# A change to a kernel

A Trainium2 kernel in raw Bass. Each change is traced through the code before it is run; then its result is given, and at the end why.

## The inputs

From the reference program:

~~~python
kernel_name = 'mk_adaln_ffn_d1_seqx_r8_f2ea4c'
~~~

The reference program's inputs, by name, type and shape:

~~~text
x: float32 [32, 32, 256]
itok_B_0_6: int32 [32]
L0_cond_W: float32 [256, 256]
L0_cond_A: float32 [8, 16, 256]
L0_cond_Bm: float32 [8, 256, 16]
L0_cond_scalings: float32 [8]
L0_ffn_w_gate: float32 [8, 256]
L0_ffn_w1: float32 [8, 704, 256]
L0_ffn_w2: float32 [8, 256, 704]
L0_ffn_w3: float32 [8, 704, 256]
~~~

## The kernel

This version passes the check below. Parts that the changes do not touch are left out, as marked.

~~~python
from contextlib import ExitStack
import concourse.bass as bass
from concourse import mybir
P = 128
TOKENS = 1024
DIM = 256
KC = DIM // P
HALF = 512
HALVES = TOKENS // HALF
BATCH, SEQ = 32, 32
ADAPTERS, RANK = 8, 16
EXPERTS = 8
HIDDEN = 704
FULL = HIDDEN // P
TAIL = HIDDEN - FULL * P
TILES = TOKENS // P
PAIRS = EXPERTS // 2
TOP = 2
IN_HALF = TILES // HALVES
ITEM_COLS = 2 * KC * P
TAILS_AT = FULL * ITEM_COLS
DOWN_AT = TAILS_AT + KC * 2 * TAIL
W_COLS = DOWN_AT + FULL * DIM
STACK_AT = W_COLS
HI_COLS = W_COLS + DIM
SLOT_COLS = HI_COLS + W_COLS
RING = 4
RING_SHIFT = 2
PIECES = [slice(0, 2 * ITEM_COLS), slice(2 * ITEM_COLS, DOWN_AT), slice(DOWN_AT, W_COLS)]
HI_PIECES = [PIECES[0], PIECES[1], slice(DOWN_AT, HI_COLS)]
RAW_LOADS = [16, 16, 48]
PK_A = 0
PK_W = PK_A + KC * P
PK_B = PK_W + KC * DIM
PK_G = PK_B + DIM
PK_S = PK_G + KC * EXPERTS
PK_COLS = PK_S + 1
SLOTS = (TOP * TOKENS + EXPERTS * (P - 1)) // P
STEPS = 3
ITEMS = SLOTS * STEPS
WIDTH = [4 * P, 4 * P, 3 * P]
UNITS = [2 * P, 2 * P, P + TAIL]
CHOICES = TOP * TILES
SELECTED = 1
GU_BANKS = 4
HBUFS = 3
WARM_UP = 11
DIRECT = 2
SENT = SLOTS - DIRECT
PER_WORD = 6
WORDS = (SLOTS + 1) // PER_WORD
BITS = 4
LATE_SLOTS = (1,)
CLEAR = SLOTS - HI_COLS // DIM
FETCHED = {2: (CLEAR, 9), 3: (9, 12), 4: (12, 18), 5: (18, 20), 6: (20, 21), 7: (21, SLOTS)}
PACE = 44
SHARES_AT = ITEMS - 22
SHARE_PARTS = 6
SHARES_BEHIND = 12
STAGED = 1
STAGED_LOW = 3
Q_IN = 128.0
LUT_MIN = -128.0
EXP_POLY = [1.2659316303564871e-11, 9.735014572243017e-09, 6.169693278934574e-06,
            0.0031588352285325527, 1.2130615711212158, 310.5437927246094, 39749.59375]
KEY_OFFSET = 8.0 * (1 - LUT_MIN / 2)
ROUND_SIGNED = 1.5 * 2.0 ** 23
ROUND_POSITIVE = 2.0 ** 23
ALU = mybir.AluOpType
ACT = mybir.ActivationFunctionType
F32 = mybir.dt.float32
F32R = mybir.dt.float32r
F16 = mybir.dt.float16
U16 = mybir.dt.uint16
I32 = mybir.dt.int32
U32 = mybir.dt.uint32
AX_X = mybir.AxisListType.X
def moe_kernel(nc, x_dram, pack_dram, idx_dram, w_dram, wtail_dram, comb_dram, out_dram):
    c_dram = nc.dram_tensor("cond_rows", (TOKENS, DIM), F32, kind="Internal").ap()
    y_dram = nc.dram_tensor("expert_rows", (TOP * TOKENS + SLOTS * P, DIM), F32, kind="Internal").ap()
    share_dram = nc.dram_tensor("shares", (P * TOP * TILES, 1), F32, kind="Internal").ap()
    with ExitStack() as ctx:
        def sb(name, shape, dt=F32):
            return ctx.enter_context(nc.sbuf_tensor(name, shape, dt))
        def ps(name):
            return ctx.enter_context(nc.psum_tensor(name, [P, HALF], F32))
        def sem(name):
            return ctx.enter_context(nc.semaphore(name))
        zeros = sb("zeros", [P, P], F32R)
        ident = sb("ident", [P, P])
        before = sb("before", [P, P], F16)
        ones = sb("ones", [P, P], F16)
        iota_r = sb("iota_r", [P, P, CHOICES], U16)
        iota_s = sb("iota_s", [P, SLOTS + 1, CHOICES], U16)
        token_id = sb("token_id", [P, CHOICES], F16)
        spare_row = sb("spare_row", [P, SLOTS + 1])
        slot_no = sb("slot_no", [1, SLOTS + 1, EXPERTS])
        tie = sb("tie", [P, TILES * EXPERTS])
        lower = sb("lower", [P, EXPERTS, EXPERTS])
        row_no = sb("row_no", [P, P])
        rt = sb("rt", [P, 5, TILES * EXPERTS])
        rs = sb("rs", [P, 4, TILES])
        picked = sb("picked", [P, TILES + 1, EXPERTS], F16)
        mask = sb("mask", [P, TOP, TILES * EXPERTS])
        masked = sb("masked", [P, TOP, TILES * EXPERTS])
        filled = sb("filled", [P, EXPERTS])
        based = sb("based", [P, EXPERTS, EXPERTS])
        base_of = sb("base_of", [P, EXPERTS])
        first_pos = sb("first_pos", [P, TILES])
        ends = sb("ends", [P, EXPERTS])
        ends_i = sb("ends_i", [P, EXPERTS], I32)
        at_slot = sb("at_slot", [1, SLOTS + 1, EXPERTS])
        slot_f = sb("slot_f", [1, SLOTS + 1])
        slot_w = sb("slot_w", [1, SLOTS + 1])
        words_f = sb("words_f", [1, WORDS])
        words = sb("words", [1, WORDS], I32)
        digits = sb("digits", [1, SLOTS + 1])
        pos = sb("pos", [P, CHOICES], U16)
        row_of = sb("row_of", [P, CHOICES], U16)
        slot_of = sb("slot_of", [P, CHOICES], U16)
        hot_r = sb("hot_r", [P, P, CHOICES], F16)
        hot_s = sb("hot_s", [P, SLOTS + 1, CHOICES], F16)
        tok_s = sb("tok_s", [P, SLOTS + 1, CHOICES], F16)
        src_i = sb("src_i", [P, SLOTS + 1], U32)
        code = sb("code", [P, SLOTS + 1])
        second = sb("second", [P, SLOTS + 1])
        token = sb("token", [P, SLOTS + 1])
        spare = sb("spare", [P, SLOTS + 1])
        dst_i = sb("dst_i", [P, SLOTS + 1], U32)
        weight = sb("weight", [P, CHOICES])
        weight_sum = sb("weight_sum", [P, TILES])
        share_at = sb("share_at", [P, DIRECT], U32)
        share = sb("share", [P, DIRECT])
        place = sb("place", [P, DIRECT])
        idx = sb("idx", [P, BATCH], I32)
# ... lines 136 to 146 left out
        raw_low_tail = sb("raw_low_tail", [P, DIM])
        raw = sb("raw", [P, HI_COLS])
        stage = rows[:, SLOTS - HI_COLS // DIM:, :].rearrange("p s d -> p (s d)")
        with ExitStack() as early:
            def sb_early(name, shape, dt=F32):
                return early.enter_context(nc.sbuf_tensor(name, shape, dt))
            x = sb_early("x", [P, KC, TOKENS])
            x_hi = sb_early("x_hi", [P, KC, TOKENS], F32R)
            x_lo = sb_early("x_lo", [P, KC, TOKENS], F32R)
            pack = sb_early("pack", [P, PK_COLS])
            pk_hi = sb_early("pk_hi", [P, PK_G], F32R)
            pk_lo = sb_early("pk_lo", [P, PK_G], F32R)
            xa = [sb_early(f"xa{i}", [P, HALF]) for i in range(HALVES)]
            c_rows = sb_early("c_rows", [P, TILES, DIM])
            w_t = sb_early("w_t", [P, KC, KC, P])
            b_t = sb_early("b_t", [P, KC, P])
            xa_hi = [sb_early(f"xa_hi{i}", [P, HALF], F32R) for i in range(HALVES)]
            xa_lo = [sb_early(f"xa_lo{i}", [P, HALF], F32R) for i in range(HALVES)]
            g_both = sb_early("g_both", [P, KC + 1, P], F32R)
            logits = sb_early("logits", [P, TOKENS])
        with ExitStack() as under:
            at_low = ((STAGED_LOW + RING_SHIFT) % RING) * SLOT_COLS + HI_COLS
            under.enter_context(nc.sbuf_tensor("under_raw_low", [P, at_low], F32))
            raw_low = under.enter_context(nc.sbuf_tensor("raw_low", [P, W_COLS], F32))
        w_all = sb("w_all", [P, RING * SLOT_COLS], F32R)
        y_back = rows[:, 0:TOP * TILES, :].rearrange("p (k t) d -> p k t d", k=TOP)
        picks = logits[:, :].rearrange("p (t r) -> p t r", r=P)
        x_back = raw[:, 0:KC * TOKENS].rearrange("p (c t) -> p c t", c=KC)
        out_sb = raw[:, KC * TOKENS:2 * KC * TOKENS].rearrange("p (c t) -> p c t", c=KC)
        here = ((EXPERTS // 2 + RING_SHIFT) % RING) * SLOT_COLS
        hot_out = w_all[:, here:here + DIRECT * TOKENS].rearrange("p (l t) -> p l t", l=DIRECT)
        here += DIRECT * TOKENS
        y_hi = w_all[:, here:here + DIRECT * DIM].rearrange("p (l d) -> p l d", l=DIRECT)
        here += DIRECT * DIM
        y_lo = w_all[:, here:here + DIRECT * DIM].rearrange("p (l d) -> p l d", l=DIRECT)
        tokens = iota_r[:, 0:TOKENS // CHOICES, :].rearrange("p a b -> p (a b)")
        gu = [ps(f"gu{i}") for i in range(GU_BANKS)]
        ht = [ps(f"ht{i}") for i in range(2)]
        ya = ps("ya")
        xt = ps("xt")
        x_in = [sem(f"x_in{i}") for i in range(3)]
        pack_a_in = sem("pack_a_in")
        pack_in = sem("pack_in")
        idx_in = sem("idx_in")
        raw_in = [sem(f"raw_in{k}") for k in range(len(PIECES))]
        pool_step = sem("pool_step")
        zeros_ready = sem("zeros_ready")
        consts_ready = sem("consts_ready")
        pk_hi_ready = sem("pk_hi_ready")
        pk_lo_ready = sem("pk_lo_ready")
        x_hi_ready = sem("x_hi_ready")
        x_lo_ready = sem("x_lo_ready")
        xa_done = sem("xa_done")
        xa_masked = sem("xa_masked")
        xa_hi_ready = sem("xa_hi_ready")
        xa_lo_ready = sem("xa_lo_ready")
        turned = sem("turned")
        turned_out = sem("turned_out")
        g_done = sem("g_done")
        g_hi_ready = sem("g_hi_ready")
        g_lo_ready = sem("g_lo_ready")
        logits_made = sem("logits_made")
        logits_out = sem("logits_out")
        logits_done = sem("logits_done")
        c_done = sem("c_done")
        c_out = sem("c_out")
        c_stored = sem("c_stored")
        dve_step = sem("dve_step")
        picked_ready = sem("picked_ready")
        ranks_done = sem("ranks_done")
        hot_ready = sem("hot_ready")
        picks_ready = sem("picks_ready")
        src_done = sem("src_done")
        src_ready = sem("src_ready")
        dst_ready = sem("dst_ready")
        slots_ready = sem("slots_ready")
        rows_in = [sem(f"rows_in{s}") for s in range(SLOTS)]
        whi_ready = sem("whi_ready")
        stage_in = [sem(f"stage_in{k}") for k in range(len(PIECES))]
        raw_low_in = [sem(f"raw_low_in{k}") for k in range(len(PIECES))]
        raw_free = [sem(f"raw_free{k}") for k in range(len(PIECES) - 1)]
        second_ready = sem("second_ready")
        w_ready = sem("w_ready")
        whi_step = sem("whi_step")
        ring_free = sem("ring_free")
        xt_done = sem("xt_done")
        xs_hi_ready = sem("xs_hi_ready")
        xs_lo_ready = sem("xs_lo_ready")
        gu_done = sem("gu_done")
        silu_done = sem("silu_done")
        hid_done = sem("hid_done")
        ht_done = sem("ht_done")
        h_hi_ready = sem("h_hi_ready")
        h_lo_ready = sem("h_lo_ready")
        down_done = sem("down_done")
        y_out = sem("y_out")
        scattered = sem("scattered")
        x_back_in = sem("x_back_in")
        y_in = [sem(f"y_in{i}") for i in range(HALVES)]
        y1_scaled = sem("y1_scaled")
        mixed = sem("mixed")
        weight_ready = sem("weight_ready")
        rows_zeroed = sem("rows_zeroed")
        share_out = sem("share_out")
        share_at_ready = sem("share_at_ready")
        share_in = sem("share_in")
        places_ready = sem("places_ready")
        y_hi_ready = sem("y_hi_ready")
        joined = sem("joined")
        out_ready = sem("out_ready")
        out_stored = sem("out_stored")
        def tok_of(h):
            return slice(h * HALF, (h + 1) * HALF)
        def as_f32(ap):
            return ap.bitcast(F32)
        def ring_at(e):
            return ((e + RING_SHIFT) % RING) * SLOT_COLS
        def hi_part(e, cols):
            return w_all[:, ring_at(e) + cols.start:ring_at(e) + cols.stop]
        def lo_part(e, cols):
            return w_all[:, ring_at(e) + HI_COLS + cols.start:ring_at(e) + HI_COLS + cols.stop]
        def stack_part(e, part):
            return w_all[part, ring_at(e) + STACK_AT:ring_at(e) + STACK_AT + DIM]
        def from_raw(e):
            return stage if e == STAGED else raw_low if e == STAGED_LOW else raw
        def raw_tail(e, part=slice(0, P)):
            return raw_low_tail[part, :] if e == STAGED_LOW else from_raw(e)[part, W_COLS:HI_COLS]
        def landed_of(e):
            return stage_in if e == STAGED else raw_low_in if e == STAGED_LOW else raw_in
        def in_raw_before(e):
            return 0 if e == STAGED + 1 else STAGED_LOW - 1 if e == STAGED_LOW + 1 else e - 1
        def turn_of(e):
            return 0 if e in (STAGED, STAGED_LOW) else e - (e > STAGED) - (e > STAGED_LOW)
        def turned_at(s):
            return 2 if s + 1 in LATE_SLOTS else 1
        LOW_HALF = slice(0, TAIL)
        def step_of(i):
            return i // STEPS, i % STEPS
        c_bank = [gu[t // 2][:, (t % 2) * DIM:(t % 2 + 1) * DIM] for t in range(TILES)]
        g_at = ya[:, 256:256 + (KC + 1) * EXPERTS]
        logits_at = [ya[:, :], xt[:, :]]
        turned_logits = ht[0][:, 0:2 * TILES * EXPERTS]
        ranks = ht[0]
        rank_cols = TILES * EXPERTS
        block = ctx.enter_context(nc.Block())
        @block.sync
        def _(sp):
            for kc in range(KC):
                sp.dma_start(x[:, kc, 0:HALF], x_dram[:, kc, 0:HALF]).then_inc(x_in[kc], 16)
            sp.dma_start(x[:, :, HALF:], x_dram[:, :, HALF:]).then_inc(x_in[2], 16)
            def raw_weights(e):
                landed = landed_of(e)
                for k, cols in enumerate(PIECES):
                    if turn_of(e) and k < 2:
                        sp.wait_ge(raw_free[k], turn_of(e))
                    elif turn_of(e):
                        sp.wait_ge(w_ready, in_raw_before(e) + 1)
                    if e == STAGED + 1 and k == 1:
                        sp.wait_ge(rows_in[1], 16)
                    sp.dma_start(from_raw(e)[:, cols], w_dram[e, :, cols]).then_inc(landed[k], 16)
                for half in range(2):
                    sp.dma_start(raw_tail(e, slice(half * TAIL, (half + 1) * TAIL)),
                                 wtail_dram[e // 2, (e % 2) * TAIL:(e % 2 + 1) * TAIL, :]).then_inc(landed[2], 16)
# ... lines 310 to 314 left out
            sp.wait_ge(zeros_ready, 1)
            sp.wait_ge(w_ready, STAGED + 1)
            sp.dma_start(y_dram[0:TOP * TOKENS, :].rearrange("(p r) (h d) -> p (r h) d", p=P, h=KC),
                         as_f32(zeros[:, :]).unsqueeze(1).broadcast_to(
                             [P, TOP * TILES * KC, P])).then_inc(rows_zeroed, 16)
            for e in range(4, EXPERTS):
                raw_weights(e)
            sp.wait_ge(w_ready, EXPERTS)
            sp.dma_start(x_back, x_dram[:, :, :]).then_inc(x_back_in, 16)
            sp.wait_ge(scattered, 16 * SENT)
            back = y_dram[0:TOP * TOKENS, :].rearrange("(k h p t) d -> k h p t d", k=TOP, h=HALVES, p=P)
            for h in range(HALVES):
                for k in range(TOP):
                    sp.dma_start(y_back[:, k, h * IN_HALF:(h + 1) * IN_HALF, :], back[k, h]).then_inc(y_in[h], 16)
            for b in range(KC * HALVES):
                sp.wait_ge(out_ready, b + 1)
                h, c = b // KC, b % KC
                sp.dma_start(out_dram[:, c, tok_of(h)], out_sb[:, c, tok_of(h)]).then_inc(out_stored, 16)
            sp.wait_ge(out_stored, 16 * KC * HALVES)
        @block.gpsimd
        def _(pool):
            nc.gpsimd.memset(as_f32(zeros[:, :]), 0.0).then_inc(zeros_ready, 1)
            nc.gpsimd.memset(as_f32(g_both[:, :, :]), 0.0).then_inc(zeros_ready, 1)
            nc.gpsimd.memset(ident[:, :], 0.0).then_inc(pool_step, 1)
            nc.gpsimd.memset(before[:, :], 1.0).then_inc(pool_step, 1)
            nc.gpsimd.memset(lower[:, :, :], float(P)).then_inc(pool_step, 1)
            nc.gpsimd.iota(adapter_i[:, :], [[0, 1]], base=0, channel_multiplier=1)
            pool.wait_ge(pool_step, 3)
            nc.gpsimd.affine_select(out=ident[:, :], in_=ident[:, :], compare_op=ALU.not_equal, fill=1.0, base=0,
                                    pattern=[[-1, P]], channel_multiplier=1).then_inc(consts_ready, 1)
            nc.gpsimd.affine_select(out=before[:, :], in_=before[:, :], compare_op=ALU.is_gt, fill=0.0, base=0,
                                    pattern=[[1, P]], channel_multiplier=-1)
            nc.gpsimd.affine_select(out=lower[:, :, :], in_=lower[:, :, :], compare_op=ALU.is_gt, fill=0.0, base=0,
                                    pattern=[[1, EXPERTS], [-1, EXPERTS]], channel_multiplier=0)
            nc.gpsimd.memset(ones[:, :], 1.0)
            for e in range(EXPERTS):
                nc.gpsimd.memset(tie[:, :].rearrange("p (t e) -> p t e", e=EXPERTS)[:, :, e:e + 1],
                                 KEY_OFFSET + EXPERTS - 1 - e)
            nc.gpsimd.iota(iota_r[:, :, :], [[1, P], [0, CHOICES]], base=0, channel_multiplier=0,
                           allow_small_or_imprecise_dtypes=True)
            nc.gpsimd.iota(iota_s[:, :, :], [[1, SLOTS + 1], [0, CHOICES]], base=0, channel_multiplier=0,
                           allow_small_or_imprecise_dtypes=True)
            nc.gpsimd.iota(row_no[:, :], [[1, P]], base=1, channel_multiplier=0,
                           allow_small_or_imprecise_dtypes=True)
            nc.gpsimd.iota(token_id[:, :], [[TOKENS, TOP], [HALF, HALVES], [1, IN_HALF]], base=1,
                           channel_multiplier=IN_HALF,
                           allow_small_or_imprecise_dtypes=True)
            nc.gpsimd.iota(spare_row[:, :], [[P, SLOTS + 1]], base=TOP * TOKENS + 1, channel_multiplier=1,
                           allow_small_or_imprecise_dtypes=True)
            for i in range(PER_WORD):
                nc.gpsimd.memset(digits[:, :].rearrange("p (w i) -> p w i", i=PER_WORD)[:, :, i:i + 1],
                                 float(1 << (BITS * i)))
            nc.gpsimd.iota(slot_no[:, :, :], [[1, SLOTS + 1], [0, EXPERTS]], base=0, channel_multiplier=0,
                           allow_small_or_imprecise_dtypes=True).then_inc(consts_ready, 1)
            def gather(s):
                nc.gpsimd.indirect_dma_start(
                    out=rows[:, s, :], out_offset=None, in_=c_dram[:, :],
                    in_offset=bass.IndirectOffsetOnAxis(ap=src_i[:, s:s + 1], axis=0)).then_inc(rows_in[s], 16)
            def low(e, k):
                cols = PIECES[k]
                return nc.gpsimd.tensor_tensor(lo_part(e, cols), from_raw(e)[:, cols], as_f32(hi_part(e, cols)),
                                               ALU.subtract)
            def tail_low(e):
                stack = stack_part(e, LOW_HALF)
                return nc.gpsimd.tensor_tensor(stack, raw_tail(e, LOW_HALF), as_f32(stack), ALU.subtract)
            pool.wait_ge(src_ready, 1)
            pool.wait_ge(c_stored, 16 * (TILES // 2))
            for s in range(1, CLEAR):
                gather(s)
            def scatter(s):
                pool.wait_ge(dst_ready, 1)
                pool.wait_ge(rows_zeroed, 16)
                pool.wait_ge(y_out, s + 1)
                nc.gpsimd.indirect_dma_start(
                    out=y_dram[:, :], out_offset=bass.IndirectOffsetOnAxis(ap=dst_i[:, s:s + 1], axis=0),
                    in_=rows[:, s, :], in_offset=None).then_inc(scattered, 16)
            def fetch(e, n):
                if FETCHED[e][0] + n < FETCHED[e][1]:
                    gather(FETCHED[e][0] + n)
            pool.wait_ge(w_ready, 2)
            for e in (2, 3):
                for k in range(len(PIECES)):
                    pool.wait_ge(whi_ready, len(PIECES) * e + k + 1)
                    ins = low(e, k)
                    if k < 2 and from_raw(e) is raw:
                        ins.then_inc(raw_free[k], 1)
                    if k < 2:
                        fetch(e, k)
                tail_low(e).then_inc(w_ready, 1)
                fetch(e, 2)
            steps = 0
            for e in range(RING, EXPERTS):
                pool.wait_ge(slots_ready, 1)
                last = nc.gpsimd.value_load(ends_i[0:1, e - RING:e - RING + 1], min_val=1, max_val=SLOTS)
                pool.wait_ge(down_done, last * STEPS)
                pool.sem_inc(ring_free, 1)
                pool.wait_ge(ring_free, e - RING + 1)
                def high(k):
                    pool.wait_ge(raw_in[k], RAW_LOADS[k] * (turn_of(e) + 1))
                    nc.gpsimd.tensor_copy(hi_part(e, HI_PIECES[k]), raw[:, HI_PIECES[k]]).then_inc(whi_step, 1)
                high(0)
                fetch(e, 0)
                for k in range(len(PIECES)):
                    if k < 2:
                        high(k + 1)
                        fetch(e, 1 + 2 * k)
                    steps += 1
                    pool.wait_ge(whi_step, steps)
                    ins = low(e, k)
                    if k < 2:
                        ins.then_inc(raw_free[k], 1)
                        fetch(e, 2 + 2 * k)
                tail_low(e).then_inc(w_ready, 1)
                fetch(e, 5)
            nc.gpsimd.iota(tokens, [[HALF, HALVES], [1, IN_HALF], [IN_HALF, P]], base=0, channel_multiplier=0,
                           allow_small_or_imprecise_dtypes=True).then_inc(pool_step, 1)
            for s in range(SENT):
                pool.wait_ge(hid_done, s + PACE)
                scatter(s)
                if s == SHARES_BEHIND:
                    pool.wait_ge(share_at_ready, 1)
                    pool.wait_ge(share_out, 16 * TOP)
                    for l in range(DIRECT):
                        nc.gpsimd.indirect_dma_start(
                            out=share[:, l:l + 1], out_offset=None, in_=share_dram[:, :],
                            in_offset=bass.IndirectOffsetOnAxis(ap=share_at[:, l:l + 1], axis=0)).then_inc(share_in, 16)
            pool.wait_ge(pool_step, 4)
            for l in range(DIRECT):
                nc.gpsimd.tensor_scalar(hot_out[:, l, :], tokens, place[:, l:l + 1], None,
                                        ALU.is_equal).then_inc(places_ready, 1)
        @block.scalar
        def _(act):
            act.dma_start(pack[:, 0:PK_W], pack_dram[:, 0:PK_W]).then_inc(pack_a_in, 16)
            act.dma_start(pack[:, PK_W:], pack_dram[:, PK_W:]).then_inc(pack_in, 16)
            act.dma_start(idx[:, :], idx_dram[:, :]).then_inc(idx_in, 16)
            nc.scalar.preload_act_table(ACT.Silu)
            def copy(out, in_):
                return nc.scalar.activation(out, in_, ACT.Copy)
            def expert_hi(e, k):
                act.wait_ge(landed_of(e)[k], RAW_LOADS[k] * (turn_of(e) + 1))
                if k == 2 and e == STAGED_LOW:
                    copy(hi_part(e, PIECES[k]), from_raw(e)[:, PIECES[k]])
                    copy(stack_part(e, slice(0, P)), raw_tail(e)).then_inc(whi_ready, 1)
                else:
                    copy(hi_part(e, HI_PIECES[k]), from_raw(e)[:, HI_PIECES[k]]).then_inc(whi_ready, 1)
            def c_copy(b):
                act.wait_ge(c_done, b + 1)
                copy(c_rows[:, 2 * b:2 * b + 2, :].rearrange("p t d -> p (t d)"), gu[b][:, :]).then_inc(c_out, 1)
                act.wait_ge(c_out, b + 1)
                h, at = 2 * b // IN_HALF, 2 * b % IN_HALF
                act.dma_start(c_dram.rearrange("(h p t) d -> p h t d", h=HALVES, p=P)[:, h, at:at + 2, :],
                              c_rows[:, 2 * b:2 * b + 2, :]).then_inc(c_stored, 16)
            act.wait_ge(pack_a_in, 16)
            copy(pk_hi[:, 0:PK_W], pack[:, 0:PK_W]).then_inc(pk_hi_ready, 1)
            for kc in range(KC):
                act.wait_ge(x_in[kc], 16)
                copy(x_hi[:, kc, 0:HALF], x[:, kc, 0:HALF]).then_inc(x_hi_ready, 1)
            act.wait_ge(x_in[2], 16)
            copy(x_hi[:, :, HALF:], x[:, :, HALF:]).then_inc(x_hi_ready, 1)
            act.wait_ge(turned, 1)
            copy(w_t[:, :, :, :].rearrange("p a b c -> p (a b c)"), xt[:, :]).then_inc(turned_out, 1)
            act.wait_ge(turned, 2)
            copy(b_t[:, :, :].rearrange("p a b -> p (a b)"), gu[3][:, 0:DIM]).then_inc(turned_out, 1)
            act.wait_ge(xa_masked, 1)
            copy(xa_hi[0][:, :], xa[0][:, :]).then_inc(xa_hi_ready, 1)
            expert_hi(0, 0)
            act.wait_ge(g_done, 1)
            act.wait_ge(zeros_ready, 2)
            copy(g_both[:, :, 0:EXPERTS], g_at.rearrange("p (c e) -> p c e", e=EXPERTS)).then_inc(g_hi_ready, 1)
            act.wait_ge(xa_masked, 2)
# ... lines 485 to 499 left out
            def silu(i):
                s, j = step_of(i)
                act.wait_ge(gu_done, i + 1)
                bank = gu[i % GU_BANKS]
                if j < 2:
                    nc.scalar.activation(sg[i % 2][:, :].rearrange("p (a b) -> p a b", b=P),
                                         bank[:, :].rearrange("p (a k b) -> p a k b", k=2, b=P)[:, :, 0, :],
                                         ACT.Silu).then_inc(silu_done, 1)
                else:
                    nc.scalar.activation(sg[i % 2][:, 0:P], bank[:, 0:P], ACT.Silu)
                    nc.scalar.activation(sg[i % 2][:, P:P + TAIL], bank[:, 2 * P:2 * P + TAIL],
                                         ACT.Silu).then_inc(silu_done, 1)
            def slot_hi(s):
                act.wait_ge(xt_done, s + 1)
                copy(xs_hi[s % 2][:, :], xt[:, 0:DIM]).then_inc(xs_hi_ready, 1)
            def hidden_hi(i):
                act.wait_ge(ht_done, i + 1)
                copy(h_hi[i % HBUFS][:, :], ht[i % 2][:, 0:2 * P]).then_inc(h_hi_ready, 1)
            def scale_first(b):
                act.wait_ge(y_in[2 * b // IN_HALF], 16 * TOP)
                for t in (2 * b, 2 * b + 1):
                    nc.scalar.activation(y_back[:, 0, t, :], y_back[:, 0, t, :], ACT.Copy,
                                         scale=weight[:, t:t + 1]).then_inc(y1_scaled, 1)
            def direct_hi(s):
                act.wait_ge(down_done, STEPS * (s + 1))
                act.wait_ge(share_in, 16 * DIRECT)
                nc.scalar.activation(y_hi[:, s - SENT, :], ya[:, 0:DIM], ACT.Copy,
                                     scale=share[:, s - SENT:s - SENT + 1]).then_inc(y_hi_ready, 1)
            slot_hi(0)
            for i in range(ITEMS + 1):
                s, j = step_of(i)
                if i < ITEMS:
                    silu(i)
                if j == turned_at(s) and s + 1 < SLOTS:
                    slot_hi(s + 1)
                if i == ITEMS:
# ... lines 536 to 545 left out
                if i == SHARES_AT + SHARE_PARTS:
                    act.wait_ge(weight_ready, 1)
                    for k in range(TOP):
# ... lines 549 to 551 left out
                        ).then_inc(share_out, 16)
                if j == 1 and SENT <= s - 1:
                    direct_hi(s - 1)
            scale_first(2)
# ... lines 556 to 558 left out
        def _(dve):
            steps = [0]
            def chain(ins):
                steps[0] += 1
                ins.then_inc(dve_step, 1)
                dve.wait_ge(dve_step, steps[0])
            def beside(ins):
                steps[0] += 1
                ins.then_inc(dve_step, 1)
            def pk_lo_part(cols, count):
                dve.wait_ge(pk_hi_ready, count)
                nc.vector.tensor_tensor(pk_lo[:, cols], pack[:, cols], as_f32(pk_hi[:, cols]),
                                        ALU.subtract).then_inc(pk_lo_ready, 1)
            def x_lo_part(kc, tok, count):
                dve.wait_ge(x_hi_ready, count)
                nc.vector.tensor_tensor(x_lo[:, kc, tok], x[:, kc, tok], as_f32(x_hi[:, kc, tok]),
                                        ALU.subtract).then_inc(x_lo_ready, 1)
            nb = HALF // SEQ
            def mask_part(h):
                dve.wait_ge(xa_done, h + 1)
                nc.vector.tensor_tensor(
                    xa[h][:, :].rearrange("p (b s) -> p b s", s=SEQ),
                    ht[h][:, :].rearrange("p (b s) -> p b s", s=SEQ),
                    adapter_mask[:, h * nb:(h + 1) * nb].unsqueeze(2).broadcast_to([P, nb, SEQ]),
                    ALU.mult).then_inc(xa_masked, 1)
            def xa_lo_part(h):
                dve.wait_ge(xa_hi_ready, h + 1)
                nc.vector.tensor_tensor(xa_lo[h][:, :], xa[h][:, :], as_f32(xa_hi[h][:, :]),
                                        ALU.subtract).then_inc(xa_lo_ready, 1)
            def first_lo(half):
                cols = slice(half * ITEM_COLS, (half + 1) * ITEM_COLS)
                dve.wait_ge(whi_ready, 1)
                return nc.vector.tensor_tensor(lo_part(0, cols), raw[:, cols], as_f32(hi_part(0, cols)), ALU.subtract)
            pk_lo_part(slice(0, PK_W), 1)
            for kc in range(KC):
# ... lines 594 to 613 left out
            def full(i):
                return rt[:, i, :]
            def by_tile(ap):
                return ap.rearrange("p (t e) -> p t e", e=EXPERTS)
            def spread(i):
                return rs[:, i, :].unsqueeze(2).broadcast_to([P, TILES, EXPERTS])
# ... lines 620 to 684 left out
            def tokens_of_rows():
                dve.wait_ge(src_done, 1)
                chain(nc.vector.tensor_copy(code[:, :], ht[1][:, 0:SLOTS + 1]))
                chain(nc.vector.tensor_scalar(second[:, :], code[:, :], TOKENS + 0.5, float(TOKENS),
                                              ALU.is_gt, ALU.mult))
                chain(nc.vector.scalar_tensor_tensor(token[:, :], code[:, :], 1.0, second[:, :],
                                                     ALU.max, ALU.subtract))
                nc.vector.tensor_scalar(src_i[:, :], token[:, :], 1.0, None, ALU.subtract).then_inc(src_ready, 1)
            def destinations():
                chain(nc.vector.scalar_tensor_tensor(spare[:, :], code[:, :], 0.0, spare_row[:, :],
                                                     ALU.is_equal, ALU.mult))
                nc.vector.scalar_tensor_tensor(dst_i[:, :], code[:, :], 1.0, spare[:, :],
                                               ALU.subtract, ALU.add).then_inc(dst_ready, 1)
                last = slice(SENT, SLOTS)
                beside(nc.vector.scalar_tensor_tensor(place[:, :], code[:, last], 1.0, second[:, last],
                                                      ALU.subtract, ALU.subtract))
                nc.vector.tensor_scalar(share_at[:, :], code[:, last], 1.0, 1.0,
                                        ALU.max, ALU.subtract).then_inc(share_at_ready, 1)
            def expert_lo(e, k):
                cols = PIECES[k]
                dve.wait_ge(whi_ready, len(PIECES) * e + k + 1)
                return nc.vector.tensor_tensor(lo_part(e, cols), from_raw(e)[:, cols], as_f32(hi_part(e, cols)),
                                               ALU.subtract)
            parts = [slice(0, 512), slice(512, 1024), slice(1024, 1536), slice(1536, 2048), slice(2048, DOWN_AT)]
            def second_lo(n):
                dve.wait_ge(whi_ready, len(PIECES) * STAGED + (1 if n < 2 else 2))
                return nc.vector.tensor_tensor(lo_part(STAGED, parts[n]), stage[:, parts[n]],
                                               as_f32(hi_part(STAGED, parts[n])), ALU.subtract)
            def expert_tail_lo(e):
                stack = stack_part(e, LOW_HALF)
                return nc.vector.tensor_tensor(stack, raw_tail(e, LOW_HALF), as_f32(stack), ALU.subtract)
            def slot_lo(s):
                dve.wait_ge(xs_hi_ready, s + 1)
                nc.vector.tensor_tensor(xs_lo[s % 2][:, :], xt[:, 0:DIM],
                                        as_f32(xs_hi[s % 2][:, :]), ALU.subtract).then_inc(xs_lo_ready, 1)
# ... lines 720 to 735 left out
            def hidden_lo(i):
                dve.wait_ge(h_hi_ready, i + 1)
                nc.vector.tensor_tensor(h_lo[i % HBUFS][:, :], ht[i % 2][:, 0:2 * P], as_f32(h_hi[i % HBUFS][:, :]),
                                        ALU.subtract).then_inc(h_lo_ready, 1)
            def slot_out(s):
                if s < SENT:
                    dve.wait_ge(down_done, STEPS * (s + 1))
                    nc.vector.tensor_copy(rows[:, s, :], ya[:, 0:DIM]).then_inc(y_out, 1)
                else:
                    dve.wait_ge(y_hi_ready, s - SENT + 1)
                    nc.vector.scalar_tensor_tensor(y_lo[:, s - SENT, :], ya[:, 0:DIM],
                                                   share[:, s - SENT:s - SENT + 1], as_f32(y_hi[:, s - SENT, :]),
                                                   ALU.mult, ALU.subtract).then_inc(y_out, 1)
            def mix(b):
                for t in (2 * b, 2 * b + 1):
                    dve.wait_ge(y1_scaled, t + 1)
                    nc.vector.scalar_tensor_tensor(y_back[:, 1, t, :], y_back[:, 1, t, :],
                                                   weight[:, TILES + t:TILES + t + 1], y_back[:, 0, t, :],
                                                   ALU.mult, ALU.add).then_inc(mixed, 1)
            def weights_of_choices(part):
                by_choice = weight[:, :].rearrange("p (k t) -> p k t", t=TILES)
                if part == 0:
                    chain(nc.vector.tensor_scalar(full(poly), full(z), EXP_POLY[0], None, ALU.mult))
                    for c in EXP_POLY[1:3]:
                        chain(nc.vector.scalar_tensor_tensor(full(poly), full(poly), c, full(z), ALU.add, ALU.mult))
                if part == 1:
                    for c in EXP_POLY[3:-1]:
                        chain(nc.vector.scalar_tensor_tensor(full(poly), full(poly), c, full(z), ALU.add, ALU.mult))
                if part == 2:
                    chain(nc.vector.tensor_scalar(full(poly), full(poly), EXP_POLY[-1], -0.5, ALU.add, ALU.add))
                    chain(nc.vector.tensor_scalar(full(poly), full(poly), ROUND_POSITIVE, ROUND_POSITIVE,
                                                  ALU.add, ALU.subtract))
                    chain(nc.vector.tensor_reduce(rs[:, total, :], by_tile(full(poly)), AX_X, ALU.add))
                if part == 3:
                    chain(nc.vector.tensor_scalar(rs[:, total, :], rs[:, total, :], 1.0, None, ALU.max))
                    beside(nc.vector.reciprocal(rs[:, most, :], rs[:, total, :]))
                    chain(nc.vector.tensor_tensor(masked[:, :, :], mask[:, :, :],
                                                  full(poly).unsqueeze(1).broadcast_to([P, TOP, TILES * EXPERTS]),
                                                  ALU.mult))
                if part == 4:
                    chain(nc.vector.tensor_reduce(weight[:, :],
                                                  masked[:, :, :].rearrange("p k (t e) -> p (k t) e", e=EXPERTS),
                                                  AX_X, ALU.add))
                    chain(nc.vector.tensor_tensor(by_choice, by_choice,
                                                  rs[:, most, :].unsqueeze(1).broadcast_to([P, TOP, TILES]),
                                                  ALU.mult))
                    chain(nc.vector.tensor_tensor(weight_sum[:, :], weight[:, 0:TILES], weight[:, TILES:], ALU.add))
                if part == 5:
                    chain(nc.vector.reciprocal(rs[:, total, :], weight_sum[:, :]))
                    nc.vector.tensor_tensor(by_choice, by_choice,
                                            rs[:, total, :].unsqueeze(1).broadcast_to([P, TOP, TILES]),
                                            ALU.mult).then_inc(weight_ready, 1)
            expert_lo(0, 1).then_inc(raw_free[1], 1)
            expert_lo(0, 2)
            slot_lo(0)
            tokens_of_rows()
            expert_tail_lo(0).then_inc(w_ready, 1)
            second_lo(0)
            for i in range(ITEMS + 2):
                s, j = step_of(i)
                if i < ITEMS:
                    hidden(i)
                if i == 0:
                    second_lo(1).then_inc(second_ready, 1)
                if j == turned_at(s) and s + 1 < SLOTS:
                    slot_lo(s + 1)
                if i == ITEMS:
                    dve.wait_ge(weight_ready, 1)
                    mix(0)
                    mix(1)
                if 1 <= i <= ITEMS:
                    hidden_lo(i - 1)
                if i == 1:
                    second_lo(2)
                if i == 2:
                    second_lo(3)
                    second_lo(4).then_inc(second_ready, 1)
                if i == 3:
                    destinations()
                    expert_lo(1, 2)
                    expert_tail_lo(1).then_inc(w_ready, 1)
                if i >= 4 and j == 1:
                    slot_out(s - 1)
                if SHARES_AT <= i < SHARES_AT + SHARE_PARTS:
                    weights_of_choices(i - SHARES_AT)
                if i == ITEMS:
                    mix(2)
            mix(3)
            dve.wait_ge(x_back_in, 16)
            for b in range(KC * HALVES):
                h, c = b // KC, b % KC
                dve.wait_ge(joined, b + 1)
                nc.vector.tensor_tensor(out_sb[:, c, tok_of(h)], gu[b][:, :], x_back[:, c, tok_of(h)],
                                        ALU.add).then_inc(out_ready, 1)
        @block.tensor
        def _(pe):
            wide_zeros = zeros[:, :].unsqueeze(1).broadcast_to([P, HALF // P, P])
            pe.wait_ge(zeros_ready, 1)
            for _ in range(WARM_UP):
                nc.tensor.matmul(ya[:, :], zeros[:, :], wide_zeros, start=True, stop=True)
            def small(at, width, kc_step, kc):
                cols = slice(at + kc * kc_step, at + kc * kc_step + width)
                return pk_hi[:, cols], pk_lo[:, cols]
            def adapters_hi(h):
                tok = tok_of(h)
                for kc in range(KC):
                    w_h, w_l = small(PK_A, P, P, kc)
                    pe.wait_ge(x_hi_ready, kc + 1 if h == 0 else KC + 1)
                    if h == kc == 0:
                        pe.wait_ge(pk_hi_ready, 1)
                    nc.tensor.matmul(ht[h][:, :], w_h, x_hi[:, kc, tok], start=kc == 0, stop=False)
                    if h == kc == 0:
                        pe.wait_ge(pk_lo_ready, 1)
                    nc.tensor.matmul(ht[h][:, :], w_l, x_hi[:, kc, tok], start=False, stop=False)
            def adapters_lo(h):
                tok = tok_of(h)
                for kc in range(KC):
                    pe.wait_ge(x_lo_ready, kc + 1 if h == 0 else KC + 1)
                    last = nc.tensor.matmul(ht[h][:, :], small(PK_A, P, P, kc)[0], x_lo[:, kc, tok],
                                            start=False, stop=kc == KC - 1)
                last.then_inc(xa_done, 1)
            def turn_small():
                pe.wait_ge(consts_ready, 1)
                pe.wait_ge(pack_in, 16)
                for oc in range(KC):
                    for kc in range(KC):
                        at = PK_W + kc * DIM + oc * P
                        last = nc.tensor.transpose(xt[:, (oc * KC + kc) * P:(oc * KC + kc + 1) * P],
                                                   pack[:, at:at + P], ident[:, :])
                last.then_inc(turned, 1)
                for oc in range(KC):
                    last = nc.tensor.transpose(gu[3][:, oc * P:(oc + 1) * P],
                                               pack[:, PK_B + oc * P:PK_B + (oc + 1) * P], ident[:, :])
                last.then_inc(turned, 1)
            def router_of_x():
                pe.wait_ge(turned_out, 2)
                for c in range(KC + 1):
                    for oc in range(KC):
                        w_c = w_t[:, oc, c, :] if c < KC else b_t[:, oc, :]
                        last = nc.tensor.matmul(g_at[:, c * EXPERTS:(c + 1) * EXPERTS], w_c,
                                                pack[:, PK_G + oc * EXPERTS:PK_G + (oc + 1) * EXPERTS],
                                                start=oc == 0, stop=oc == KC - 1, skip_group_check=True)
                last.then_inc(g_done, 1)
            def base(t):
                tok = slice(t * P, (t + 1) * P)
                for kc in range(KC):
                    w_h, w_l = small(PK_W, DIM, DIM, kc)
                    for n, (v, w) in enumerate(((x_hi, w_h), (x_hi, w_l), (x_lo, w_h))):
                        nc.tensor.matmul(c_bank[t], v[:, kc, tok], w, start=t % 2 == 0 and kc == n == 0, stop=False,
                                         skip_group_check=True)
            def low_rank(t):
                h, at = t // (TILES // HALVES), t % (TILES // HALVES)
                tok = slice(at * P, (at + 1) * P)
                w_h, w_l = small(PK_B, DIM, 0, 0)
                nc.tensor.matmul(c_bank[t], xa_hi[h][:, tok], w_h, start=False, stop=False, skip_group_check=True)
                nc.tensor.matmul(c_bank[t], xa_hi[h][:, tok], w_l, start=False, stop=False, skip_group_check=True)
                return nc.tensor.matmul(c_bank[t], xa_lo[h][:, tok], w_h, start=False, stop=t % 2 == 1,
                                        skip_group_check=True)
            def logits_of_x(h):
                for kc in range(KC):
                    for n, v in enumerate((x_hi, x_lo)):
                        nc.tensor.matmul(logits_at[h], g_both[:, kc, :], v[:, kc, tok_of(h)],
                                         start=kc == n == 0, stop=False)
            def logits_of_xa(h):
                nc.tensor.matmul(logits_at[h], g_both[:, KC, :], xa_hi[h][:, :], start=False, stop=False)
                return nc.tensor.matmul(logits_at[h], g_both[:, KC, :], xa_lo[h][:, :], start=False, stop=True)
            def turn_logits(h):
                pe.wait_ge(logits_out, h + 1)
                for t in range(h * TILES // HALVES, (h + 1) * TILES // HALVES):
                    last = nc.tensor.transpose(turned_logits[:, 2 * EXPERTS * t:2 * EXPERTS * (t + 1)],
                                               logits[0:2 * EXPERTS, t * P:(t + 1) * P],
                                               ident[0:2 * EXPERTS, 0:2 * EXPERTS])
                return last
# ... lines 909 to 922 left out
            def conditioned(b):
                for t in (2 * b, 2 * b + 1):
                    base(t)
                for t in (2 * b, 2 * b + 1):
                    last = low_rank(t)
                last.then_inc(c_done, 1)
# ... lines 929 to 958 left out
            def turn_slot(s):
                pe.wait_ge(rows_in[s], 16)
                for kc in range(KC):
                    last = nc.tensor.transpose(xt[:, kc * P:(kc + 1) * P], rows[:, s, kc * P:(kc + 1) * P], ident[:, :])
                last.then_inc(xt_done, 1)
            def moving(at, offset, count):
                cols = w_all[:, bass.ds(at + offset, count * 2 * P)]
                return cols.rearrange("p (a b) -> p a b", b=2 * P)[:, :, 0:P]
            def gate_up(i, at):
# ... lines 968 to 976 left out
                for kc in range(KC):
                    for part in (HI_COLS, 0):
                        nc.tensor.matmul(out, stay_hi[:, kc * P:(kc + 1) * P], moving(at, part + first + kc * P, n),
                                         start=kc == 0 and part == HI_COLS, stop=False)
                if j == 1 and (s == 0 or (s + 1) % PER_WORD == 0) and s + 1 < SLOTS:
                    word[(s + 1) // PER_WORD] = load_word((s + 1) // PER_WORD)
                if j == 2 and s + 1 < SLOTS:
                    at_of[s + 1] = slot_code(s + 1)
                if j == 0:
# ... lines 986 to 990 left out
            def turn_hidden(i):
                pe.wait_ge(hid_done, i + 1)
                for q in range(2):
                    last = nc.tensor.transpose(ht[i % 2][:, q * P:(q + 1) * P], hid[i % HBUFS][:, q * P:(q + 1) * P],
                                               ident[:, :])
                last.then_inc(ht_done, 1)
            def down(i, at):
                s, j = step_of(i)
                pe.wait_ge(h_lo_ready, i + 1)
                if s and j == 0:
                    pe.wait_ge(y_out, s)
                out = ya[:, 0:DIM]
                for q in range(2):
                    stay_hi = h_hi[i % HBUFS][:, q * P:(q + 1) * P]
                    stay_lo = h_lo[i % HBUFS][:, q * P:(q + 1) * P]
                    if j == 2 and q == 1:
                        w_stack = w_all[:, bass.ds(at + STACK_AT, DIM)]
                        nc.tensor.matmul(out, stay_hi, w_stack, start=False, stop=False)
# ... lines 1009 to 1017 left out
            def load_word(w):
                if w == 0:
                    pe.wait_ge(slots_ready, 1)
                return nc.tensor.value_load(words[0:1, w:w + 1], min_val=0, max_val=(1 << (BITS * PER_WORD)) - 1)
            def slot_code(s):
                code = pe.snap((word[s // PER_WORD] >> (BITS * (s % PER_WORD))) & ((1 << BITS) - 1))
                return code, pe.snap(((code + (RING_SHIFT - 1)) & (RING - 1)) * SLOT_COLS)
            def join_part(b, l, part, first=False, last=False):
                h, c = b // KC, b % KC
                return nc.tensor.matmul(gu[b][:, :], part[:, l, c * P:(c + 1) * P], hot_out[:, l, tok_of(h)],
                                        start=first, stop=last, skip_group_check=True)
            def join(b, l, first=False):
                join_part(b, l, y_hi, first=first)
                join_part(b, l, y_lo)
            def turn_sent(t):
                pe.wait_ge(mixed, t + 1)
                for c in range(KC):
                    b = t // (TILES // HALVES) * KC + c
                    at = t % (TILES // HALVES) * P
                    last = nc.tensor.matmul(gu[b][:, at:at + P], y_back[:, 1, t, c * P:(c + 1) * P], ident[:, :],
                                            is_transpose=True, start=False, stop=False, skip_group_check=True)
                    if t == TILES - 1:
                        last.then_inc(joined, 1)
            word = {}
            at_of = {0: (1, ring_at(0))}
            for i in range(ITEMS + 2):
                s, j = step_of(i)
                if i < ITEMS:
# ... lines 1046 to 1049 left out
                    gate_up(i, at_of[s][1])
                if j == turned_at(s) and s + 1 < SLOTS:
                    turn_slot(s + 1)
                if i == ITEMS:
# ... lines 1054 to 1057 left out
                if 1 <= i <= ITEMS:
                    turn_hidden(i - 1)
                if j == 2 and 0 < s < SLOTS - 1:
                    pe.wait_ge(w_ready, at_of[s + 1][0])
                if i == ITEMS + 1:
                    join(0, 0, first=True)
                if i >= 2:
                    if i == 2:
                        pe.wait_ge(w_ready, 1)
                    if i == 2 + STEPS:
                        pe.wait_ge(w_ready, STAGED + 1)
                    down(i - 2, at_of[(i - 2) // STEPS][1])
            for t in range(TILES // HALVES):
# ... lines 1071 to 1082 left out
def kernel(**inputs):
# ... lines 1084 to 1086 left out
    def chunked(a):
        return a.reshape(KC, P, *a.shape[1:]).swapaxes(0, 1)
# ... lines 1089 to 1114 left out
    args = [nc.dram_tensor(k, v.shape, mybir.dt.from_np(v.dtype), kind="ExternalInput").ap()
            for k, v in arrays.items()]
    comb_dram = nc.dram_tensor("combine_t", (EXPERTS, TOKENS), F32, kind="Internal").ap()
    out = nc.dram_tensor("out_t", (P, KC, TOKENS), F32, kind="ExternalOutput").ap()
# ... lines 1119 to 1122 left out
~~~

## The check

Each version is built for the chip and then run in the instruction-level simulator with its race detector on. The run must end, and the outputs must be finite and agree with the reference within bounds. A version can fail by a data race, a semaphore race, a deadlock, NaN or inf, wrong values, a read of memory that it has not written, or a refusal by the build. The simulator fills memory that was never written with NaN and refuses most reads of bytes that still belong to an earlier tile. The race detector takes semaphore waits and drains, with what follows from them, as order. Queue order serves between TensorE's matmuls and transposes, except in the row-tile case below; on another engine it does not order a compute instruction's write after an earlier compute instruction's read, whatever the distance. It also counts as data races, when nothing orders them, two engines on one PSUM bank and 32-partition quadrant, reads included; two matmuls from different row tiles of one tiling mode into one bank and quadrant; and two Pool instructions in which different Q7 cores both read or both write the same 16 partitions, the cores being counted from each operand's start partition. A wait on an engine's compute instruction covers its earlier compute instructions. Most reads of SBUF or PSUM bytes last written under another tensor's name are refused, padding included.

## Change 1, to the kernel above

~~~diff
--- before.py
+++ after.py
@@ -52,7 +52,8 @@
 BITS = 4
 LATE_SLOTS = (1,)
 CLEAR = SLOTS - HI_COLS // DIM
-FETCHED = {2: (CLEAR, 9), 3: (9, 12), 4: (12, 18), 5: (18, 20), 6: (20, 21), 7: (21, SLOTS)}
+FETCHED = {2: (CLEAR, 10), 3: (10, 14), 4: (14, 18), 5: (18, 20), 6: (20, 21), 7: (21, SLOTS)}
+SHARED_AT = {8: 2, 13: 3}
 PACE = 44
 SHARES_AT = ITEMS - 22
 SHARE_PARTS = 6
@@ -226,6 +227,7 @@
         raw_low_in = [sem(f"raw_low_in{k}") for k in range(len(PIECES))]
         raw_free = [sem(f"raw_free{k}") for k in range(len(PIECES) - 1)]
         second_ready = sem("second_ready")
+        third_ready = sem("third_ready")
         w_ready = sem("w_ready")
         whi_step = sem("whi_step")
         ring_free = sem("ring_free")
@@ -393,15 +395,16 @@
                     gather(FETCHED[e][0] + n)
             pool.wait_ge(w_ready, 2)
             for e in (2, 3):
-                for k in range(len(PIECES)):
+                for k in range(len(PIECES) - 1):
                     pool.wait_ge(whi_ready, len(PIECES) * e + k + 1)
                     ins = low(e, k)
-                    if k < 2 and from_raw(e) is raw:
+                    if from_raw(e) is raw:
                         ins.then_inc(raw_free[k], 1)
-                    if k < 2:
-                        fetch(e, k)
-                tail_low(e).then_inc(w_ready, 1)
-                fetch(e, 2)
+                    fetch(e, k)
+                for n in range(2, 4):
+                    fetch(e, n)
+                pool.wait_ge(third_ready, e - 1)
+                pool.sem_inc(w_ready, 1)
             steps = 0
             for e in range(RING, EXPERTS):
                 pool.wait_ge(slots_ready, 1)
@@ -814,6 +817,9 @@
                     destinations()
                     expert_lo(1, 2)
                     expert_tail_lo(1).then_inc(w_ready, 1)
+                if i in SHARED_AT:
+                    expert_lo(SHARED_AT[i], 2)
+                    expert_tail_lo(SHARED_AT[i]).then_inc(third_ready, 1)
                 if i >= 4 and j == 1:
                     slot_out(s - 1)
                 if SHARES_AT <= i < SHARES_AT + SHARE_PARTS:
~~~

### Trace

1. The hunks.
- Hunk 1: `FETCHED[2]` becomes (CLEAR, 10), `FETCHED[3]` (10, 14), `FETCHED[4]` (14, 18); new `SHARED_AT = {8: 2, 13: 3}`. Touches `rows` slots and `rows_in[s]`.
- Hunk 2: new semaphore `third_ready`.
- Hunk 3: for e = 2, 3 Pool runs only `low(e, 0)` and `low(e, 1)`, has four fetch calls, waits on `third_ready`, then `sem_inc(w_ready, 1)`. The wait `whi_ready >= 3e+3`, `low(e, 2)` and `tail_low(e)` leave Pool.
- Hunk 4: DVE runs `expert_lo(e, 2)` and `expert_tail_lo(e)` for e = 2 at i = 8 and e = 3 at i = 13, incrementing `third_ready`.

2. Constants. ITEM_COLS = 512, TAILS_AT = 2560, DOWN_AT = 2816, W_COLS = 4096, HI_COLS = 4352. SLOTS = 3064 // 128 = 23, ITEMS = 69. CLEAR = 23 − 17 = 6, so `stage` is `rows[:, 6:23]`. `turn_of(2)` = 1, `turn_of(3)` = 0, `turn_of(4)` = 2.

3. Is every slot gathered once? Early gathers cover 1..5. For e = 2 the range is 6..9, four slots, with n = 0, 1, 2, 3. For e = 3 it is 10..13, four slots. For e = 4 it is 14..17, calls n = 0, 1, 2, 3 in the ring loop, with n = 4, 5 empty. The ranges join with no gap or repeat. All these gathers overwrite `stage`, and they remain behind `pool.wait_ge(w_ready, 2)`, which DVE raises after its last read of `stage` at i == 3.

4. DVE operands. `expert_lo(2, 2)` writes `lo_part(2, 2816:4096)` and reads `raw` and `hi_part`; all are SBUF from partition 0. `expert_tail_lo` reads `raw_tail(e, 0:64)` and the stack on partitions 0..63, so both inputs start in quadrant 0. For e = 3 the sources are `raw_low` and `raw_low_tail`, loaded under those names by `raw_weights`. The wait is `whi_ready >= 9` for e = 2 and `>= 12` for e = 3. In `expert_hi` the k == 2 copy waits on `landed[2]` at 48·(turn+1), which includes the tail halves, and writes the stack before incrementing. Both DVE reads are ordered through that wait.

5. Neighbours. `expert_lo` writes `lo_part`, outside the stack columns, and `expert_tail_lo` works in place on the stack within one instruction: disjoint bytes. Pool's `low(e, 0)` and `low(e, 1)` write other columns of the same ring slot. These pairs do not overlap.

6. `w_ready` counts. DVE gives 1 (expert 0) and 2 (i == 3). Pool's `sem_inc` gives 3 after `third_ready >= 1` and 4 after `third_ready >= 2`. Each increment sits behind the previous one through its engine's own order or Pool's waits, so every value has one source. `third_ready` has two increments from one engine, waited at 1 and 2.

7. What does the new `w_ready` increment cover? Before the change it was attached to `tail_low(e)`, a Pool engine instruction, and so covered `low(e, 0..2)`. Now it is `pool.sem_inc`, after a wait on a DVE semaphore only. The Trainium skill, page "PSUM — Partial Sum Buffer", states that a sequencer-only semaphore operation waits for earlier instructions to be dispatched, not completed. So `w_ready >= 3` orders DVE's piece 2 and tail, but not Pool's `low(2, 0)` and `low(2, 1)`; `w_ready >= 4` likewise for expert 3.

8. Does another chain order `low(2, k)` before PE's reads of `lo_part(2, 0:2816)`? `gate_up` reads `moving(at, part + first + kc * P, n)` with `part = HI_COLS`, behind `pe.wait_ge(w_ready, at_of[s + 1][0])`. For e = 2, `low` increments `raw_free[k]`, but only SP waits for that increment: `sp.wait_ge(raw_free[k], 2)` before expert 4's loads. Those loads reach Pool in `high(k)` for e = 4, which sits behind `down_done >= last * STEPS` and then feeds `w_ready` 5, too late for expert 2's slots. The gathers Pool issues after `low` increment `rows_in[s]`, which PE waits on, but they are DMA completions, not waits on a Pool compute instruction. For e = 3, `from_raw(3)` is `raw_low`, so `low(3, 0)` and `low(3, 1)` carry no increment at all. The first Pool compute increment after them is `whi_step` in `high(0)` for e = 4, seen by PE through `w_ready` 5. Part of `gate_up` is left out (lines 968 to 976, 986 to 990); the semaphore list holds no other signal raised by these Pool instructions. Finding: Pool's writes to `lo_part(2)` and `lo_part(3)` pieces 0 and 1 are unordered against PE's matmul reads in the first slot of each expert.

9. Can DVE at i = 8 block in a cycle? It waits `whi_ready >= 9`, which needs ACT's `expert_hi(2, 2)`, which needs SP's expert 2 piece 2, behind `w_ready >= in_raw_before(2) + 1 = 1`. Where ACT issues `expert_hi(2, k)` and `expert_hi(3, k)` lies in left-out lines (485 to 499, 536 to 545); not settled here.

10. Can PE wait on `w_ready >= 3` before DVE reaches i = 8? PE waits at j == 2 for slot s+1's code: i = 5 for slot 2, i = 8 for slot 3, i = 11 for slot 4, i = 14 for slot 5. DVE reaches its i = 8 block after `hidden(8)` (needs `gate_up(8)`), `hidden_lo(7)` (needs `turn_hidden(7)`, PE i = 8, before the wait) and no `slot_lo` beyond `turn_slot(3)` at i = 7. So a wait at PE i = 8 is met; a wait at i = 5 for expert 2 would hang. That needs slot 2 to belong to expert 2, meaning experts 0 and 1 hold one slot each. 2048 choices over 8 experts average 256 rows, two to three slots each, so expert 2 starts near slot 4 to 6. For expert 3, DVE's i = 13 block needs `hidden_lo(12)`, PE i = 13; a wait at PE i = 11 for code 4 (slot 4 in expert 3) would hang. With average loads expert 3 starts at slot 6 or later. The routing is data-dependent, so a hang is possible but unlikely.

11. Gather timing. Slots 10..13 are now issued after `third_ready >= 1` (DVE i = 8) and `whi_ready >= 11`; PE needs slot 10 at i = 28. Slots 14..17 follow `third_ready >= 2` (DVE i = 13) and expert 0's downs; PE needs slot 14 at i = 40. No cycle forms there.

12. SP's reuse of `raw`. Expert 4 piece 2 waits `w_ready >= in_raw_before(4) + 1 = 3`, which follows `third_ready >= 1` and so DVE's reads of `raw[:, 2816:4352]`. Pieces 0 and 1 wait `raw_free[k] >= 2`, raised on completion of `low(2, k)`. Both write-after-read orders hold.

13. Weighing. The unordered pair of step 8 stands on every schedule as soon as a slot of expert 2 is computed: PE reads `lo_part(2)` with no wait that covers Pool's `low(2, 0)` and `low(2, 1)`. The hang of steps 9 and 10 needs skewed routing or an unseen ACT placement and ranks below. The forecast is a data race between Pool's `tensor_tensor` write into `w_all` and the `gate_up` matmul that reads it.

Verdict before the run: it fails with a data race (chance of passing: 12 in 100).

### Result

The version failed with a data race.

~~~text
RaceCondition: Single-core race (core 0)
READ(w_all) without proper synchronization with prior op WRITE(w_all) which is Pool instruction #41, but this READ is only synchronized with Pool instructions through #35.
Prior Instruction I-185 :  PL TensorTensor wait:S[whi_ready]>=7 out=[dt.float32r@w_all_set+4352:[[33792, 128], [1, 1024]]] in=[dt.float32@raw_set:[[4352, 128], [1, 1024]], dt.float32@w_all_set:[[33792, 128], [1, 1024]]] op=AluOpType.subtract  update:S[raw_free0]++1
Current Instruction I-2794 :  PE Matmult out=[dt.float32@gu2_set:[[512, 128], [1, 512]]] in=[dt.float32r@w_all_set:R[PE_tmp_2792][[33792, 128], [256, 4], [1, 128]], dt.float32r@xs_hi0_set:[[256, 128], [1, 128]]] start_tensor_calc=True stop_tensor_calc=False tile_size=(128, 128) tile_position=(0, 0) 
~~~

## Trying a fix

Steps 7 and 8 found this: Pool #41 is `low(2, 0)` (w_all+4352, `whi_ready` at 7, update `raw_free0`), unordered before PE's I-2794. Pool must wait for its own `low(e, 1)` before `sem_inc`: `raw_free[1]` serves expert 2; expert 3 needs a new semaphore.

~~~diff
--- before.py
+++ after.py
@@ -229,4 +229,5 @@
         second_ready = sem("second_ready")
         third_ready = sem("third_ready")
+        low_done = sem("low_done")
         w_ready = sem("w_ready")
         whi_step = sem("whi_step")
@@ -401,8 +402,14 @@
                     if from_raw(e) is raw:
                         ins.then_inc(raw_free[k], 1)
+                    elif k == 1:
+                        ins.then_inc(low_done, 1)
                     fetch(e, k)
                 for n in range(2, 4):
                     fetch(e, n)
                 pool.wait_ge(third_ready, e - 1)
+                if from_raw(e) is raw:
+                    pool.wait_ge(raw_free[1], turn_of(e) + 1)
+                else:
+                    pool.wait_ge(low_done, 1)
                 pool.sem_inc(w_ready, 1)
             steps = 0
~~~

Each wait on `low(e, 1)` also covers `low(e, 0)`, so `w_ready` 3 and 4 carry both engines' pieces. `raw_free[1]` reaches 2 only with `low(2, 1)`, and its next increment comes later on Pool; `low_done` has one increment. Pool waits only for work it has already issued, so no cycle arises. The remaining risk is an order that rests on the left-out lines, such as the placement of `expert_hi`, and weighs little. Chance of passing: 88 in 100.

The patched version passed the check.

The run confirms that Pool's wait on its own `low(e, 1)` lets the bare `sem_inc` carry both engines' pieces. It does not test the `low_done` hunk for expert 3 alone, and the patched version was not run on a chip. The patch cures the fault and keeps pieces 2 and the tails on DVE. At the new wait Pool issues nothing further until `low(e, 1)` has completed. The try says that Pool must wait and that expert 3 needs a new semaphore, which is too strong: the same page of the Trainium skill also allows the increment to sit on a drain instruction, which waits for the engine to go idle. That form was not run.

## Why change 1 failed

The deciding rule comes from the Trainium skill, page "PSUM — Partial Sum Buffer": a semaphore update run by the sequencer alone waits for earlier instructions to be dispatched, not to complete, whereas an update attached to an engine instruction fires on completion.

In the passing kernel the increment attached to `tail_low(e)` covered `low(e, 0)` and `low(e, 1)`. A chip is exposed as well, since PE waits on no completion signal of those writes before the read; whether timing hides it is not run.

The trace in hindsight. The forecast was right. Steps 7 and 8 decided it. Step 11 is false in one detail on which nothing rests: `fetch(3, 0)` issues slot 10 behind `whi_ready >= 10`, and only slots 11..13 are behind `whi_ready >= 11`. Step 8 rested partly on left-out `gate_up` lines; the message confirms that they hold no covering wait for the pair it names. Step 9 left ACT's placement open and step 10 guessed at average expert loads. The patched version keeps DVE's `whi_ready` waits at i = 8 and i = 13 and Pool's `third_ready` waits, and its run ended, so neither hang arises for these inputs; other routings are not run. The matching race for expert 3 was not reported; the wait on `low_done` covers it.

To carry over. When a `then_inc` on an engine's compute instruction is replaced by a bare `sem_inc`, list the reads and writes of that engine which the old increment covered and find, for each later access on another engine or DMA that conflicts with one of them, a wait that still follows its completion.
